# Moving all score masking to VectorE, the own-chunk value spread to ScalarE, and the last layernorm tile to GpSimd

A Trainium2 kernel in raw Bass, reviewed for correctness before it was run.

## The reference

~~~python
import numpy as np
import jax
import jax.numpy as jnp
def _softmax(x, axis=-1):
    return jax.nn.softmax(x, axis=axis)
def _gelu(x):
    return jax.nn.gelu(x, approximate=True)
def _silu(x):
    return jax.nn.silu(x)
def _sigmoid(x):
    return jax.nn.sigmoid(x)
def _layernorm(x, axis=-1, eps=1e-05):
    m = jnp.mean(x, axis=axis, keepdims=True)
    v = jnp.var(x, axis=axis, keepdims=True)
    return (x - m) / jnp.sqrt(v + eps)
def _scatter_add(tgt, idx, src, axis=0):
    return tgt.at[idx].add(src)
def _segment_sum(src, seg, n):
    return jax.ops.segment_sum(src, seg, n)
kernel_name = 'mk_prb_d1_jaxref_r8_52eec8'
def setup_inputs(seed: int=0):
    np.random.seed(seed)
    _w = jnp.asarray
    def _L0_attn_setup():
        import jax, jax.numpy as jnp
        import numpy as np
        D = 128
        H = 16
        DK = D // H
        CHUNK = 64
        EPS = 1e-05
        def _layernorm_noaffine(k):
            mu = jnp.mean(k, axis=-1, keepdims=True)
            var = jnp.mean((k - mu) ** 2, axis=-1, keepdims=True)
            return (k - mu) / jnp.sqrt(var + EPS)
        def _linear_attn(x, W_qkv, W_o):
            B, L, Dm = x.shape
            qkv = (x @ W_qkv).reshape(B, L, 3, H, DK)
            q, k, v = (qkv[:, :, 0], qkv[:, :, 1], qkv[:, :, 2])
            k = _layernorm_noaffine(k)
            nC = L // CHUNK
            to_chunks = lambda t: t.reshape(B, nC, CHUNK, H, DK).transpose(1, 0, 2, 3, 4)
            qc, kc, vc = (to_chunks(q), to_chunks(k), to_chunks(v))
            causal = jnp.tril(jnp.ones((CHUNK, CHUNK), dtype=bool))
            def step(S, chunk):
                q_c, k_c, v_c = chunk
                inter = jnp.einsum('bhde,bthe->bthd', S, q_c)
                scores = jnp.einsum('bthd,bshd->bhts', q_c, k_c)
                scores = jnp.where(causal, scores, 0.0)
                intra = jnp.einsum('bhts,bshd->bthd', scores, v_c)
                S = S + jnp.einsum('bthd,bthe->bhde', v_c, k_c)
                return (S, inter + intra)
            S0 = jnp.zeros((B, H, DK, DK), dtype=x.dtype)
            _, ys = jax.lax.scan(step, S0, (qc, kc, vc))
            y = ys.transpose(1, 0, 2, 3, 4).reshape(B, L, Dm)
            return y @ W_o
        key = jax.random.key(seed)
        k1, k2, k3 = jax.random.split(key, 3)
        x = jax.random.normal(k1, (4, 512, D), dtype=jnp.float32)
        W_qkv = jax.random.normal(k2, (D, 3 * D), dtype=jnp.float32) * 0.02
        W_o = jax.random.normal(k3, (D, D), dtype=jnp.float32) * 0.02
        return {'x': x, 'W_qkv': W_qkv, 'W_o': W_o}
    _L0_attn_in = _L0_attn_setup()
    def _L0_ffn_setup():
        import jax, jax.numpy as jnp
        import numpy as np
        E, D, F = (8, 128, 512)
        LN_EPS = 1e-05
        key = jax.random.key(seed)
        k = jax.random.split(key, 8)
        x = jax.random.normal(k[0], (4, 256, D), jnp.float32)
        centroids = jax.random.normal(k[1], (E, D), jnp.float32) * 0.1
        ln_g = jnp.ones((E, D), jnp.float32)
        ln_b = jnp.zeros((E, D), jnp.float32)
        w1 = jax.random.normal(k[2], (E, F, D), jnp.float32) * (1.0 / np.sqrt(D))
        b1 = jnp.zeros((E, F), jnp.float32)
        w2 = jax.random.normal(k[3], (E, D, F), jnp.float32) * (1.0 / np.sqrt(F))
        b2 = jnp.zeros((E, D), jnp.float32)
        return {'input_features': x, 'centroids': centroids, 'ln_g': ln_g, 'ln_b': ln_b, 'w1': w1, 'b1': b1, 'w2': w2, 'b2': b2}
    _L0_ffn_in = _L0_ffn_setup()
    _d = {'L0_attn_x': _L0_attn_in['x'], 'L0_attn_W_qkv': _L0_attn_in['W_qkv'], 'L0_attn_W_o': _L0_attn_in['W_o'], 'L0_ffn_centroids': _L0_ffn_in['centroids'], 'L0_ffn_ln_g': _L0_ffn_in['ln_g'], 'L0_ffn_ln_b': _L0_ffn_in['ln_b'], 'L0_ffn_w1': _L0_ffn_in['w1'], 'L0_ffn_b1': _L0_ffn_in['b1'], 'L0_ffn_w2': _L0_ffn_in['w2'], 'L0_ffn_b2': _L0_ffn_in['b2']}
    _x0 = _d['L0_attn_x']
    _d['L0_attn_x'] = jax.random.normal(jax.random.fold_in(jax.random.key(seed), 1), (8, 1024, 128), dtype=_x0.dtype)
    del _x0
    return _d
def reference(L0_attn_x, L0_attn_W_qkv, L0_attn_W_o, L0_ffn_centroids, L0_ffn_ln_g, L0_ffn_ln_b, L0_ffn_w1, L0_ffn_b1, L0_ffn_w2, L0_ffn_b2):
    def _L0_attn_ref(x, W_qkv, W_o):
        import jax, jax.numpy as jnp
        import numpy as np
        D = 128
        H = 16
        DK = D // H
        CHUNK = 64
        EPS = 1e-05
        def _layernorm_noaffine(k):
            mu = jnp.mean(k, axis=-1, keepdims=True)
            var = jnp.mean((k - mu) ** 2, axis=-1, keepdims=True)
            return (k - mu) / jnp.sqrt(var + EPS)
        def _linear_attn(x, W_qkv, W_o):
            B, L, Dm = x.shape
            qkv = (x @ W_qkv).reshape(B, L, 3, H, DK)
            q, k, v = (qkv[:, :, 0], qkv[:, :, 1], qkv[:, :, 2])
            k = _layernorm_noaffine(k)
            nC = L // CHUNK
            to_chunks = lambda t: t.reshape(B, nC, CHUNK, H, DK).transpose(1, 0, 2, 3, 4)
            qc, kc, vc = (to_chunks(q), to_chunks(k), to_chunks(v))
            causal = jnp.tril(jnp.ones((CHUNK, CHUNK), dtype=bool))
            def step(S, chunk):
                q_c, k_c, v_c = chunk
                inter = jnp.einsum('bhde,bthe->bthd', S, q_c)
                scores = jnp.einsum('bthd,bshd->bhts', q_c, k_c)
                scores = jnp.where(causal, scores, 0.0)
                intra = jnp.einsum('bhts,bshd->bthd', scores, v_c)
                S = S + jnp.einsum('bthd,bthe->bhde', v_c, k_c)
                return (S, inter + intra)
            S0 = jnp.zeros((B, H, DK, DK), dtype=x.dtype)
            _, ys = jax.lax.scan(step, S0, (qc, kc, vc))
            y = ys.transpose(1, 0, 2, 3, 4).reshape(B, L, Dm)
            return y @ W_o
        return _linear_attn(x, W_qkv, W_o)
    def _L0_ffn_ref(input_features, centroids, ln_g, ln_b, w1, b1, w2, b2):
        import jax, jax.numpy as jnp
        import numpy as np
        E, D, F = (8, 128, 512)
        LN_EPS = 1e-05
        x = input_features.reshape(-1, D)
        aff = jax.lax.stop_gradient(x) @ centroids.T
        assign = jnp.argmax(aff, axis=1)
        onehot = jax.nn.one_hot(assign, E, dtype=x.dtype)
        mu = jnp.mean(x, axis=-1, keepdims=True)
        var = jnp.mean((x - mu) ** 2, axis=-1, keepdims=True)
        xhat = (x - mu) * jax.lax.rsqrt(var + LN_EPS)
        xn = xhat[None, :, :] * ln_g[:, None, :] + ln_b[:, None, :]
        h = jax.nn.relu(jnp.einsum('etd,efd->etf', xn, w1) + b1[:, None, :])
        y = x[None, :, :] + jnp.einsum('etf,edf->etd', h, w2) + b2[:, None, :]
        alpha = jax.nn.sigmoid(x @ centroids.T)
        a = alpha.T[:, :, None]
        gated = a * y + (1.0 - a) * x[None, :, :]
        out = jnp.einsum('te,etd->td', onehot, gated)
        return out.reshape(input_features.shape)
    x = L0_attn_x
    xn = _layernorm(x, axis=-1)
    x = x + _L0_attn_ref(xn, L0_attn_W_qkv, L0_attn_W_o) + _L0_ffn_ref(xn, L0_ffn_centroids, L0_ffn_ln_g, L0_ffn_ln_b, L0_ffn_w1, L0_ffn_b1, L0_ffn_w2, L0_ffn_b2)
    return x
_drawn_inputs = setup_inputs
def setup_inputs(seed=0):
    import zlib
    import numpy as np
    out = dict(_drawn_inputs(seed))
    spreads = {'L0_ffn_ln_g': (1.0, 0.2),
     'L0_ffn_ln_b': (0.0, 0.364),
     'L0_ffn_b1': (0.0, 0.375),
     'L0_ffn_b2': (0.0, 0.271)}
    factors = {}
    for name, (base, spread) in spreads.items():
        noise = np.random.default_rng([zlib.crc32(name.encode()), seed]).standard_normal(out[name].shape)
        drawn = base * np.exp(spread * noise) if base else spread * noise
        out[name] = jnp.asarray(drawn.astype(out[name].dtype))
    for name, factor in factors.items():
        out[name] = (out[name] * factor).astype(out[name].dtype)
    return out
~~~

## The kernel before

This version passed the check below.

Parts that the change does not touch are left out, as marked.

~~~python
import concourse.bass as bass
from concourse import mybir
from contextlib import ExitStack
F32, BF16 = mybir.dt.float32, mybir.dt.bfloat16
I32, U32 = mybir.dt.int32, mybir.dt.uint32
ALU = mybir.AluOpType
ACT = mybir.ActivationFunctionType
AX = mybir.AxisListType.X
def reach(eng, sem, value):
    if value > 0:
        eng.wait_ge(sem, value)
def moe_attention_kernel(nc, x, w_qkv, w_o, centroids, ln_g, ln_b, w1, b1, w2, b2, out):
    B, L, D = x.shape
    E, F, _ = w1.shape
    P = 128
    H = 16
    DK = D // H
    NCH = L // P
    NT = B * NCH
    NTOK = B * L
    HALF = B // 2
    NQ = NT // HALF
    G = 4
    J = H // G
    FC = F // P
    NS = NT + E - 1
    ROW = D + 4
    RING = 8
    ROUNDS = (NS + RING - 1) // RING
    DEEP = 16
    EPS = 1e-5
    BATCH = G * HALF
    NB = NT // BATCH
    CH = 64
    NC = P // CH
    PAIRS = J // 2
    LATE = 9
    RT = 72
    assert RT >= NTOK // P + 1
    PAIR = 2
    NH = NT // PAIR
    ROUTED = LATE * HALF // PAIR
    STEPS = [(0, 0, B // 2), (0, B // 2, B)] + [(c, 0, B) for c in range(1, NCH)]
    RAW = 3
    x_v = x.rearrange("b (c p) d -> p c b d", p=P)
    slots_d = nc.dram_tensor("slots_d", ((E * RT + 1) * P, ROW), F32, kind="Internal").ap()
    out_v = out.rearrange("b (c p) d -> p c b d", p=P)
    slots_v = slots_d.rearrange("(k p) r -> p k r", p=P)
    out_rows = out.rearrange("b l d -> (b l) d")
    ctx = ExitStack()
    with ctx:
        def sb(name, shape, dt=F32):
            return ctx.enter_context(nc.sbuf_tensor(name, shape, dt))
        def sem(name):
            return ctx.enter_context(nc.semaphore(name))
        S = {}
        def s(name):
            if name not in S:
                S[name] = sem(name)
            return S[name]
        def bcast(v, axis, n):
            shape = list(v.shape)
            return v.unsqueeze(axis).to_broadcast(shape[:axis] + [n] + shape[axis:])
        WE = F + FC * D
# ... lines 65 to 79 left out
        NSM = E * FC + 3 * E
# ... lines 81 to 101 left out
        TW = NC * PAIRS * CH
        pr = sb("pr", [P, 2, G, PAIR * TW])
        y = sb("y", [P, 2, HALF * P])
        SW = J * DK
        GW = 64
# ... lines 107 to 153 left out
        BANK = 512
        sc = ctx.enter_context(nc.psum_tensor("sc", [P, G * BANK], F32))
        SC = [sc[:, g * BANK:(g + 1) * BANK] for g in range(G)]
        banks = [ctx.enter_context(nc.psum_tensor(f"bank{i}", [P, BANK], F32)) for i in range(4)]
        FA, FB, Y = banks[0], banks[1], banks[2:4]
        RANK = HALF * GW
        def own_columns(up, par, c):
            v = vz[CH * up:CH * (up + 1), par, c, 0, 0, 0, 2 * DK * up:2 * DK * up + DK]
            return bass.AP(tensor=vz, offset=v.offset,
                           ap=[[2 * NC * HALF * G * PAIRS * SW, CH], [PAIRS * SW, HALF * G], [SW + DK, PAIRS], [1, DK]])
        def values_of(up, c):
            return vp[CH * c:CH * (c + 1), :].rearrange("p (q j d) -> p q j d", j=J, d=DK)[:, :, 2 * up:2 * up + 2, :]
        def by_act(h):
            return 1 if h < ROUTED else 0
        def inner(k):
            return SC[2 + k % 2] if k else FA
        def out_early(n):
            return n % 2 == 1 and n < 9
        block = ctx.enter_context(nc.Block())
        def expert_registers(eng):
            return [eng.alloc_register(f"expert{j}") for j in range(RING + 4)]
        def load_experts(eng, regs, i):
            eng.load(regs, eid_i[0:1, RING * i:RING * i + RING + 4])
            return [eng.snap(r, min_val=0, max_val=E - 1) for r in regs]
        @block.sync
        def _(sp):
            def load_tokens(c):
                if c == 2:
                    sp.wait_ge(s("lnx_act"), 2)
                if c > 2:
                    sp.wait_ge(s("lnx_act"), c)
                    sp.wait_ge(s("lnx_pool"), 2 * (c - 2))
                if c >= 2:
                    sp.wait_ge(s("lnx_dve"), c)
                sp.dma_start(xin[:, c % 2, :, :], x_v[:, c, :, :]).then_inc(s(f"x_in{c + 1}"), 16)
            def load_resid(n):
                half = n % 2
                reach(sp, s(f"attn_out{half}"), 16 * (n // 2))
                sp.dma_start(res[:, half, :, :], x_v[:, n // 2, half * HALF:(half + 1) * HALF, :])\
                  .then_inc(s(f"resid_in{half}"), 16)
            def load_expert(e):
                reach(sp, s("w1_ps"), e - RAW + 1)
                reach(sp, s("w2_ps"), e - RAW + 1)
# ... lines 197 to 255 left out
            for a in range(2):
                sp.wait_ge(s(f"scattered{a}"), 16 * NT // 2)
            load_slots(0)
            store_quad(NQ - 2)
# ... lines 260 to 265 left out
        def _(pool):
            pool.memset(ident[:, :], 0.0).then_inc(s("pool_c"), 1)
            pool.memset(causal[:, :], 1.0).then_inc(s("pool_c"), 1)
            pool.memset(headmask[:, :], 1.0).then_inc(s("pool_c"), 1)
            pool.memset(ones_v[:, :], 1.0).then_inc(s("pool_c"), 1)
# ... lines 271 to 274 left out
            pool.affine_select(out=causal[:, :], in_=causal[:, :], compare_op=ALU.is_ge, fill=0.0, base=CH,
                               pattern=[[1, CH]], channel_multiplier=-1).then_inc(s("pool_m"), 1)
            hm = headmask[:, :].rearrange("p (h d) -> p h d", d=DK)
            pool.affine_select(out=hm, in_=hm, compare_op=ALU.is_ge, fill=0.0, base=0,
# ... lines 279 to 282 left out
            pool.affine_select(out=hm, in_=hm, compare_op=ALU.is_ge, fill=0.0, base=DK - 1,
                               pattern=[[DK, H], [0, DK]], channel_multiplier=-1).then_inc(s("pool_m"), 1)
            pool.affine_select(out=causal[0:CH, :], in_=causal[0:CH, :], compare_op=ALU.is_ge, fill=0.0, base=0,
                               pattern=[[1, CH]], channel_multiplier=-1).then_inc(s("pool_m"), 1)
            pool.iota(iot_i[:, :], [[1, NS]], base=0, channel_multiplier=0).then_inc(s("pool_m"), 1)
            pool.iota(id_i[:, :].rearrange("p (c b) -> p c b", b=B), [[P, NCH], [L, B]], base=0,
                      channel_multiplier=1).then_inc(s("pool_m"), 1)
            pool.iota(tail0_i[:, :], [[RT * P, E]], base=0, channel_multiplier=0).then_inc(s("pool_m"), 1)
            pool.wait_ge(s("zero_ready"), 1)
            pool.memset(empty[:, D + 2:D + 3].bitcast(I32), NTOK).then_inc(s("zero_ready"), 1)
            pool.wait_ge(s("pool_m"), 8)
            pool.wait_ge(s("lnx_dve"), 2)
            for c in range(NC):
                pool.memset(vz[:, 1, c, :, :, :, :], 0.0).then_inc(s("vz_zero1"), 1)
            pool.wait_ge(s("vz_zero1"), NC)
            sent = [0]
            def ln_norm(st, tiles):
                c = STEPS[st][0]
                pool.wait_ge(s("rstd_ready"), st + 1)
                for b in tiles:
                    t = c * B + b
                    last = pool.tensor_scalar(rows[:, t, 0:D], xin[:, c % 2, b, :], mv[:, t, 0:1], rstd[:, t:t + 1],
                                              ALU.subtract, ALU.mult)
                last.then_inc(s("lnx_pool"), 1)
            def values_own(n):
                pool.wait_ge(s("v_sb"), n + 1)
                reach(pool, s("av_ps"), 2 * (n - 1))
                if n == 0:
                    pool.wait_ge(s("vz_zero0"), NC)
                reach(pool, s("pr_even"), min(2 * n, ROUTED))
                for a in range(2):
                    reach(pool, s(f"scattered{a}"), 16 * ((sent[0] + 1 - a) // 2))
                pool.tensor_copy(own_columns(0, n % 2, 0), values_of(0, 0))
                pool.tensor_copy(own_columns(1, n % 2, 1), values_of(1, 1)).then_inc(s("vz_own"), 1)
                pool.wait_ge(s("vz_own"), n + 1)
            def mask_scores(h):
                pool.wait_ge(s("se_sb"), h + 1)
                pv = pr[:, h % 2, 0, :].rearrange("p (j t) -> p j t", t=CH)
                pool.tensor_tensor(pv, pv, bcast(causal[:, :], 1, PAIR * TW // CH), ALU.mult).then_inc(s("pr_even"), 1)
            def send_rows(count):
                for t in range(sent[0], min(NT, sent[0] + count)):
                    if t % BATCH == 0:
                        pool.wait_ge(s("route_done"), t // BATCH + 1)
                        pool.wait_ge(s("rows_done"), t // BATCH + 1)
                    pool.indirect_dma_start(slots_d, bass.IndirectOffsetOnAxis(ap=pos_i[:, t:t + 1], axis=0),
                                            rows[:, t, :], None, bounds_check=E * RT * P - 1, oob_is_err=False)\
                        .then_inc(s(f"scattered{t % 2}"), 16)
                    sent[0] = t + 1
            def opening(n):
                if n <= NCH - 1:
                    pool.wait_ge(s("xT_ps"), 2 * n + 2)
                else:
                    pool.wait_ge(s("w2_ps"), n - 7)
            def state_middle(n):
# ... lines 337 to 339 left out
                if n < 2:
                    pool.tensor_copy(smid[:, :, :], dstate[:, 0, :, :]).then_inc(s("smid_ready"), 1)
                else:
                    pool.tensor_tensor(smid[:, :, :], state[:, half * HALF:(half + 1) * HALF, :], dstate[:, 0, :, :],
                                       ALU.add).then_inc(s("smid_ready"), 1)
            def state_end(n):
                half = n % 2
                pool.wait_ge(s("dstb_sb"), n + 1)
                pool.wait_ge(s("smid_ready"), n + 1)
                reach(pool, s("intera_ps"), n - 1)
                pool.tensor_tensor(state[:, half * HALF:(half + 1) * HALF, :], smid[:, :, :], dstate[:, 1, :, :],
                                   ALU.add).then_inc(s("state_ready"), 1)
            values_own(0)
            for h in range(NH):
                n = h // 2
                if h % 2 == 0 and n >= 4:
                    opening(n)
                    send_rows(1)
                if h < ROUTED:
                    mask_scores(h)
                if h % 2 == 0:
                    if n < LATE:
                        state_middle(n)
                        state_end(n)
                    if n >= 4:
                        pool.wait_ge(s("av_ps"), h)
                        send_rows(1 if n + 1 < NCH else 2)
                    if n + 1 < NCH:
                        ln_norm(n + 2, range(4))
                        ln_norm(n + 2, (4,))
                elif n + 1 < NCH:
                    values_own(n + 1)
                    if n >= 3:
                        send_rows(1)
                else:
                    pool.wait_ge(s("av_ps"), h)
                    send_rows(3 if n < LATE else 4)
                    if n + 1 < LATE:
                        values_own(n + 1)
            assert sent[0] == NT
            for half in range(2):
                pool.wait_ge(s(f"attn_out{half}"), 16 * NCH)
            def scatter_out(k):
                a = k % DEEP
                pool.wait_ge(s("ye_ready"), k + 1)
                pool.indirect_dma_start(out_rows,
                                        bass.IndirectOffsetOnAxis(ap=xs[:, a, D + 2:D + 3].bitcast(U32), axis=0),
                                        ye[:, a, :], None, bounds_check=NTOK - 1, oob_is_err=False,
# ... lines 388 to 391 left out
        def _(act):
            def ln_root(st):
# ... lines 394 to 397 left out
                nc.scalar.activation(std[:, c % 2, lo:hi], mv[:, c * B + lo:c * B + hi, 1], ACT.Sqrt, bias=eps[:, 0:1])\
                    .then_inc(s("std_ready"), 1)
            def ln_norm(st, tiles):
                c = STEPS[st][0]
                act.wait_ge(s("nmr_ready"), st + 1)
# ... lines 403 to 407 left out
            def xT_copy(u, bank):
                act.wait_ge(s("xT_ps"), u + 1)
                nc.scalar.activation(xT[:, HALF * u:HALF * (u + 1), :],
                                     bank[:, :].rearrange("p (i t) -> p i t", t=P), ACT.Copy).then_inc(s("xT_sb"), 1)
            def affT_copy(b):
                act.wait_ge(s("affT_ps"), b + 1)
                reach(act, s("aff_ps"), b)
                nc.scalar.activation(affT[:, :], Y[0][:, :], ACT.Copy).then_inc(s("affT_sb"), 1)
            def q_expand(n, j):
                if j == 0:
# ... lines 418 to 423 left out
            def q_copy(n):
                reach(act, s("inter_ps"), n - 1)
                nc.scalar.activation(qT[:, n % 2, :], FA[:, :], ACT.Copy).then_inc(s("qT_sb"), 1)
            def k_square(n):
                act.wait_ge(s("kn_sb"), n + 1)
# ... lines 429 to 431 left out
                act.wait_ge(s("kvar_ready"), n + 1)
                reach(act, s("krs_ready"), n)
                nc.scalar.activation(kstd[:, :], kvar[:, :], ACT.Sqrt, scale=1.0 / DK, bias=eps[:, 0:1])\
                    .then_inc(s("kstd_ready"), 1)
            def second_root(b):
                act.wait_ge(s("var2_ready"), b + 1)
                tiles = slice(b * BATCH, (b + 1) * BATCH)
                nc.scalar.activation(tmp_nt2[:, tiles], tmp_nt[:, tiles], ACT.Sqrt, bias=eps[:, 0:1])\
                    .then_inc(s("std2_ready"), 1)
            def score_copy(h):
                act.wait_ge(s("sc_ps"), h + 1)
                reach(act, s("av_ps"), h - 1)
                nc.scalar.activation(pr[:, h % 2, 0, :], SC[0], ACT.Copy).then_inc(s("se_sb"), 1)
            def values_own(n):
                act.wait_ge(s("v_sb"), n + 1)
                reach(act, s("av_ps"), 2 * (n - 1))
                nc.scalar.activation(own_columns(0, n % 2, 0), values_of(0, 0), ACT.Copy)
                nc.scalar.activation(own_columns(1, n % 2, 1), values_of(1, 1), ACT.Copy).then_inc(s("vz_own"), 1)
            def values_across(n):
                act.wait_ge(s("v_sb"), n + 1)
                if n < 2:
                    act.wait_ge(s(f"vz_zero{n}"), NC)
                reach(act, s("av_ps"), 2 * (n - 1))
                nc.scalar.activation(own_columns(0, n % 2, 1), values_of(0, 1), ACT.Copy)
                nc.scalar.activation(own_columns(1, n % 2, 0), values_of(1, 0), ACT.Copy).then_inc(s("vz_across"), 1)
            def small_copy():
                act.wait_ge(s("small_ps"), 1)
                nc.scalar.activation(smallT[:, 0:NSM], Y[1][:, 0:NSM], ACT.Copy).then_inc(s("small_sb"), 1)
            def kT_copy(n):
                act.wait_ge(s("kT_ps"), n + 1)
                reach(act, s("sc_ps"), 2 * (n - 1))
                nc.scalar.activation(kT[:, n % 2, :], FB[:, :], ACT.Copy).then_inc(s("kT_sb"), 1)
            def kn_copy(n):
                act.wait_ge(s("kn_ps"), n + 1)
                reach(act, s("ds_ps"), n - 1)
                nc.scalar.activation(kn[:, n % 2, :], FB[:, :], ACT.Copy).then_inc(s("kn_sb"), 1)
            def y_copy(n):
                act.wait_ge(s("av_ps"), 2 * n + 2)
                reach(act, s("out_ps"), n - 1)
                nc.scalar.activation(y[:, n % 2, :], Y[n % 2][:, :], ACT.Copy).then_inc(s("y_sb"), 1)
            def w1_copy(e):
                act.wait_ge(s("w1_ps"), e + 1)
                nc.scalar.activation(wts[:, WE * e:WE * e + F], FA[:, :], ACT.Copy, scale=gT[:, e:e + 1])\
                    .then_inc(s("w1_sb"), 1)
            def w2_copy(e):
                act.wait_ge(s("w2_ps"), e + 1)
                act.wait_ge(s("v_ps"), 2 * e + 2)
                nc.scalar.activation(wts[:, WE * e + F:WE * (e + 1)], FB[:, :], ACT.Copy).then_inc(s("w2_sb"), 1)
            act.wait_ge(s("eps_ready"), 1)
            nc.scalar.activation(junk[:, :], eps[:, :], ACT.Sqrt)
            ln_root(0)
            ln_norm(0, (0, 1))
            ln_root(1)
            xT_copy(0, SC[0])
            ln_norm(1, (4, 5))
            act.wait_ge(s("masks_ready"), 1)
            for j in range(J):
                q_expand(0, j)
            k_square(0)
            xT_copy(1, Y[0])
            k_root(0)
            score_copy(0)
            q_copy(0)
            values_across(0)
            for h in range(NH):
                n = h // 2
                more = n + 1 < NQ
                norm = n + 1 < NCH
                if h and by_act(h):
                    score_copy(h)
                if h % 2 == 0:
                    if more:
                        kT_copy(n + 1)
                    if norm:
                        ln_root(n + 2)
                    if n:
                        y_copy(n - 1)
                    if more:
                        kn_copy(n + 1)
                        k_square(n + 1)
                    if norm:
                        ln_norm(n + 2, (5, 6))
                    if n in (2, 4, 6, 8):
                        second_root(n // 2 - 1)
                else:
                    if more:
                        q_expand(n + 1, 0)
                        k_root(n + 1)
                        for j in range(1, J):
                            q_expand(n + 1, j)
                    if n < 8 and n % 2 == 1:
                        affT_copy(n // 2)
                    if more:
                        q_copy(n + 1)
                    if more:
                        values_across(n + 1)
                    if more and n + 1 >= LATE:
                        values_own(n + 1)
                    if norm:
                        xT_copy(2 * n + 2, FA)
                        xT_copy(2 * n + 3, FB)
                    elif n - 7 < E:
                        w1_copy(n - 7)
                        w2_copy(n - 7)
                    if n == 0:
                        small_copy()
            def se_xT(k):
                act.wait_ge(s("sex_ps"), k + 1)
                reach(act, s("h_ps"), k - 1)
                nc.scalar.activation(xsT[:, k % 2, :], SC[k % 2][:, 0:P], ACT.Copy).then_inc(s("sex_sb"), 1)
            def se_xT_first():
                act.wait_ge(s("sex_ps"), 2)
                nc.scalar.activation(xsT[:, :, :], FB[:, 0:2 * P].rearrange("p (a t) -> p a t", t=P), ACT.Copy)\
                    .then_inc(s("sex_sb"), 2)
            def se_relu(k, e):
# ... lines 547 to 580 left out
        def _(dve):
# ... lines 582 to 599 left out
            for c in range(NC):
                nc.vector.memset(vz[:, 0, c, :, :, :, :], 0.0).then_inc(s("vz_zero0"), 1)
            def ln_stats(st, tiles):
                c, lo, hi = STEPS[st]
                dve.wait_ge(s(f"x_in{st}"), 16)
# ... lines 605 to 619 left out
            def ln_shift(st):
                c, lo, hi = STEPS[st]
                nc.vector.scalar_tensor_tensor(out=nmr[:, c * B + lo:c * B + hi], in0=mv[:, c * B + lo:c * B + hi, 0],
                                               scalar=-1.0, in1=rstd[:, c * B + lo:c * B + hi], op0=ALU.mult,
                                               op1=ALU.mult).then_inc(s("nmr_ready"), 1)
            def ln_norm(st, tiles):
                c = STEPS[st][0]
                for b in tiles:
                    t = c * B + b
                    last = nc.vector.tensor_scalar(rows[:, t, 0:D], xin[:, c % 2, b, :], mv[:, t, 0:1], rstd[:, t:t + 1],
                                                   ALU.subtract, ALU.mult)
                last.then_inc(s("lnx_dve"), 1)
            ln_stats(0, range(*STEPS[0][1:]))
            ln_moments(0)
# ... lines 634 to 644 left out
            link(nc.vector.tensor_scalar(tmp_nt[:, 0:H], tmp_nt[:, 0:H], 1.0 / DK, None, ALU.mult))
            nc.vector.tensor_tensor(wk, wk, bcast(tmp_nt[:, 0:H], 2, DK), ALU.subtract).then_inc(s("wqkv_ready"), 1)
            ln_inverse(1)
            ln_shift(1)
# ... lines 649 to 666 left out
            def v_scale(n, bank):
                dve.wait_ge(s("v_ps"), n + 1)
                dve.wait_ge(s("krs_ready"), n + 1)
                reach(dve, s("ds_ps"), n)
                reach(dve, s("vz_own"), n)
                reach(dve, s("vz_across"), n)
                nc.vector.tensor_tensor(vp[:, :].rearrange("p (q d) -> p q d", d=DK),
                                        bank[:, :].rearrange("p (q d) -> p q d", d=DK), bcast(krs[:, :], 2, DK),
                                        ALU.mult).then_inc(s("v_sb"), 1)
            def score_mask(h):
                dve.wait_ge(s("sc_ps"), h + 1)
                reach(dve, s("av_ps"), h - 1)
                a = by_act(h)
                nc.vector.tensor_tensor(pr[:, h % 2, a:G, :].rearrange("p g (j t) -> p (g j) t", t=CH),
                                        sc[:, a * BANK:G * BANK].rearrange("p (j t) -> p j t", t=CH),
                                        bcast(causal[:, :], 1, (G - a) * PAIR * TW // CH), ALU.mult).then_inc(s("so_sb"), 1)
            def dstate_first(n):
                dve.wait_ge(s("ds_ps"), n + 1)
                reach(dve, s("smid_ready"), n)
                nc.vector.tensor_tensor(dstate[:, 0, :, :], Y[n % 2][:, 0:HALF * GW].rearrange("p (i k) -> p i k", k=GW),
                                        bcast(smask[:, :], 1, HALF), ALU.mult).then_inc(s("dsta_sb"), 1)
            def dstate_second(n):
                reach(dve, s("state_ready"), n)
                nc.vector.tensor_tensor(dstate[:, 1, :, :], FA[:, 0:HALF * GW].rearrange("p (i k) -> p i k", k=GW),
                                        bcast(smask[:, :], 1, HALF), ALU.mult).then_inc(s("dstb_sb"), 1)
            def state_steps(n):
                st = state[:, (n % 2) * HALF:(n % 2 + 1) * HALF, :]
# ... lines 694 to 758 left out
            def second_rstd(b):
                tiles = slice(b * BATCH, (b + 1) * BATCH)
                dve.wait_ge(s("std2_ready"), b + 1)
                nc.vector.reciprocal(rows[:, tiles, D], tmp_nt2[:, tiles]).then_inc(s("rows_done"), 1)
            def ranks(b):
                dve.wait_ge(s("rank_ps"), b + 1)
                if b == NB - 1:
                    link(nc.vector.tensor_scalar(cnt_i[:, :], FA[:, RANK + BATCH * E:RANK + BATCH * E + E], float(P - 1), None, ALU.add))
                nc.vector.tensor_tensor(rank[:, :, :], FA[:, RANK:RANK + BATCH * E].rearrange("p (t e) -> p t e", e=E),
                                        ohb[:, b * BATCH:(b + 1) * BATCH, :], ALU.mult).then_inc(s("rank_sb"), 1)
            def places(b):
                tiles = slice(b * BATCH, (b + 1) * BATCH)
                dve.wait_ge(s("rank_sb"), b + 1)
                link(nc.vector.tensor_reduce(out=top[:, tiles], in_=rank[:, :, :], axis=AX, op=ALU.add))
                nc.vector.tensor_copy(pos_i[:, tiles], top[:, tiles]).then_inc(s("route_done"), 1)
            def tiles_of_experts():
                nc.vector.scalar_tensor_tensor(out=tail_i[:, :], in0=cnt_i[:, :], scalar=float(1 - P), in1=tail0_i[:, :],
# ... lines 776 to 801 left out
            def se_shift(k, e):
# ... lines 803 to 805 left out
                nc.vector.scalar_tensor_tensor(out=yb[:, k % 2, :], in0=b2b[:, e, :], scalar=xs[:, a, D + 1:D + 2],
                                               in1=xs[:, a, 0:D], op0=ALU.mult, op1=ALU.add).then_inc(s("yb_ready"), 1)
            def se_result(k):
                a = k % DEEP
# ... lines 810 to 826 left out
            for h in range(NH):
                n = h // 2
                more = n + 1 < NQ
                norm = n + 1 < NCH
                stat = n + 2 < NCH
                if h % 2 == 0:
                    score_mask(h)
                    dstate_first(n)
                    dstate_second(n)
                    if n in (3, 5, 7, 9):
                        ranks(n // 2 - 1)
                    if n >= LATE:
                        state_steps(n)
                    if norm:
                        ln_inverse(n + 2)
                        ln_shift(n + 2)
                        ln_norm(n + 2, (7,))
                    if stat:
                        ln_stats(n + 3, range(4))
                    if n in (2, 4, 6, 8):
                        second_norm(n // 2 - 1)
                        choose(n // 2 - 1)
                    if n in (3, 5, 7, 9):
                        places(n // 2 - 1)
                    if n == LATE:
                        tiles_of_experts()
                    if n == LATE + 1:
                        experts_of_slots()
                    if n and out_early(n):
                        result(n - 1)
                    if n >= 8:
# ... lines 858 to 887 left out
            result(NQ - 1)
            dve.wait_ge(s("sc_ps"), NH)
            dve.wait_ge(s("b2_in"), 16)
            for i in range(ROUNDS):
# ... lines 892 to 904 left out
        def _(pe):
            mm = nc.tensor.matmul
            pe.wait_ge(s("ident_ready"), 1)
            def keep_busy(count):
                for _ in range(count):
                    nc.tensor.transpose(SC[3][:, 0:P], ident[:, :], ident[:, :])
            keep_busy(22)
            def small_transpose():
                pe.wait_ge(s("small_in"), 64)
                nc.tensor.transpose(Y[1][:, 0:NSM], small[:, :], ident[0:NSM, 0:NSM]).then_inc(s("small_ps"), 1)
            def x_transpose(u, bank):
                pe.wait_ge(s("lnx_act") if u < 2 else s("lnx_pool"), u + 1 if u < 2 else u - 1)
                if u >= 2 and u % 2:
                    pe.wait_ge(s("lnx_act"), u // 2 + 2)
                if u < 2 or u % 2:
                    pe.wait_ge(s("lnx_dve"), u + 1 if u < 2 else u // 2 + 2)
                for i in range(HALF):
                    last = nc.tensor.transpose(bank[:, i * P:(i + 1) * P], rows[:, HALF * u + i, 0:D], ident[:, :])
                last.then_inc(s("xT_ps"), 1)
            def affinities(b):
                n = 2 * b + 1
                pe.wait_ge(s("res_ready"), n)
                pe.wait_ge(s("xT_sb"), HALF * (b + 1))
                pe.wait_ge(s("small_sb"), 2)
                for g in range(G):
# ... lines 930 to 938 left out
            def first_left(n):
                pe.wait_ge(s("xT_sb") if n + 1 < NCH else s("w1_sb"), 2 * n + 3 if n + 1 < NCH else n - 6)
            def second_left(n):
                pe.wait_ge(s("xT_sb") if n + 1 < NCH else s("w2_sb"), 2 * n + 4 if n + 1 < NCH else n - 6)
            def q_project(n):
                if n:
# ... lines 945 to 977 left out
            def state_step(n):
                pe.wait_ge(s("kn_sb"), n + 1)
                pe.wait_ge(s("v_sb"), n + 1)
                bank_y_free(n)
                if n == 0:
                    pe.wait_ge(s("qT_sb"), 1)
                    pe.wait_ge(s("xT_sb"), 2)
                else:
                    first_left(n - 1)
                if n == 1:
# ... lines 988 to 990 left out
                for i in range(HALF):
                    for a in range(P // GW):
                        for c, bank in ((0, Y[n % 2]), (1, FA)):
                            r, k = slice(CH * c, CH * (c + 1)), slice(i * D + GW * a, i * D + GW * (a + 1))
                            last = mm(bank[GW * a:GW * (a + 1), i * GW:(i + 1) * GW], kn[r, n % 2, k], vp[r, k], start=True,
                                      stop=True)
                last.then_inc(s("ds_ps"), 1)
            def scores(h):
                n = h // 2
                if h % 2 == 0:
                    pe.wait_ge(s("kT_sb"), n + 1)
                    pe.wait_ge(s("qx_sb"), n + 1)
                reach(pe, s("se_sb"), min(h, ROUTED))
                reach(pe, s("so_sb"), h)
                for b in range(PAIR):
                    i = h % 2 * PAIR + b
                    for c in range(NC):
                        tok = slice(i * P + CH * c, i * P + CH * (c + 1))
                        at = b * TW + c * PAIRS * CH
                        for up in range(2):
                            for g in range(G):
                                r = slice(SW * g, SW * (g + 1))
                                last = mm(SC[g][CH * up:CH * (up + 1), at:at + PAIRS * CH],
                                          kT[r, n % 2, tok], qx[r, n % 2, i, 2 * up:2 * up + 2, CH * c:CH * (c + 1)],
                                          start=True, stop=True)
                last.then_inc(s("sc_ps"), 1)
            def bank_y_free(n):
                reach(pe, s("res_ready"), n - 1)
                if n % 2 == 0 and 2 <= n <= 8:
                    pe.wait_ge(s("aff_sb"), n // 2)
            def inter_first(n):
                half = n % 2
                if n >= 2:
# ... lines 1024 to 1026 left out
                    for i in range(HALF):
                        for a in range(P // GW):
                            r = slice(GW * a, GW * (a + 1))
                            last = mm(Y[half][r, i * P:i * P + CH], state[r, half * HALF + i, :],
                                      qT[r, half, i * P:i * P + CH], start=(i == 0), stop=False)
                    last.then_inc(s("intera_ps"), 1)
            def inter_second(n):
# ... lines 1034 to 1036 left out
                for i in range(HALF):
                    for a in range(P // GW):
                        r = slice(GW * a, GW * (a + 1))
                        last = mm(Y[half][r, i * P + CH:(i + 1) * P], smid[r, i, :], qT[r, half, i * P + CH:(i + 1) * P],
                                  start=False, stop=False)
                last.then_inc(s("inter_ps"), 1)
            def products(h):
                n = h // 2
                half = n % 2
                if h % 2 == 0:
                    pe.wait_ge(s("dsta_sb"), n + 1)
                    pe.wait_ge(s("vz_own"), n + 1)
                    pe.wait_ge(s("vz_across"), n + 1)
                pe.wait_ge(s("pr_even"), min(h + 1, ROUTED))
                pe.wait_ge(s("so_sb"), h + 1)
                for b in range(PAIR):
                    i = h % 2 * PAIR + b
                    for c in range(NC):
                        for p in range(PAIRS):
                            for g in range(G):
                                k = b * TW + (c * PAIRS + p) * CH
                                last = mm(Y[half][SW * g:SW * (g + 1), i * P + CH * c:i * P + CH * (c + 1)],
                                          vz[:, half, c, i, g, p, :], pr[:, h % 2, g, k:k + CH],
                                          start=(n < 2 and i == 0 and c == 0 and p == 0),
                                          stop=(i == HALF - 1 and c == NC - 1 and p == PAIRS - 1))
                last.then_inc(s("av_ps"), 1)
            def output(n):
                pe.wait_ge(s("y_sb"), n + 1)
# ... lines 1065 to 1089 left out
            for h in range(NH):
# ... lines 1091 to 1107 left out
                else:
# ... lines 1109 to 1122 left out
                    if more:
                        pe.wait_ge(s("v_sb"), n + 2)
                    if norm:
                        x_transpose(2 * n + 3, FB)
# ... lines 1127 to 1150 left out
                              ws[:, k % 3, F + c * D:F + (c + 1) * D], start=(c == 0), stop=(c == FC - 1))
                last.then_inc(s("d_ps"), 1)
            pe.wait_ge(s("w2_sb"), E)
            se_trans(0)
            se_trans(1)
            pe.wait_ge(s("w1_sb"), E)
            pe.wait_ge(s("dstb_sb"), NQ)
            se_up(0)
            products(NH - 1)
            pe.wait_ge(s("se_sb"), ROUTED)
            se_up(1)
            output(NQ - 1)
            for k in range(NS):
                if k > 1:
                    se_up(k)
                if k + 2 < NS:
                    se_trans(k + 2)
                if k:
                    se_down(k - 1)
            se_down(NS - 1)
_INS = ["L0_attn_x", "L0_attn_W_qkv", "L0_attn_W_o", "L0_ffn_centroids", "L0_ffn_ln_g", "L0_ffn_ln_b", "L0_ffn_w1",
        "L0_ffn_b1", "L0_ffn_w2", "L0_ffn_b2"]
def kernel(**inputs):
# ... lines 1174 to 1179 left out
    for name in _INS:
        a = _np.ascontiguousarray(inputs[name])
        arrays[f"in_{name}_dram"] = a
        args.append(nc.dram_tensor(f"in_{name}_dram", a.shape, _mybir.dt.from_np(a.dtype), kind="ExternalInput").ap())
    args.append(nc.dram_tensor("out_dram", inputs["L0_attn_x"].shape, _mybir.dt.from_np(_np.dtype("float32")),
# ... lines 1185 to 1189 left out
~~~

## The change

The change simplifies how the attention half is divided among the engines. VectorE now masks all four score banks straight out of PSUM for every half step, so the ScalarE copy and GpSimd multiply of bank 0 go away. ScalarE spreads both the own and the across values into `vz` for every quad. GpSimd, freed of those jobs, takes layernorm tiles 0–4 and 7 of each later chunk in three pieces around the state update, and sends three rows in each odd half step from n = 3.

~~~diff
--- before.py
+++ after.py
@@ -38,9 +38,8 @@
     RT = 72
     assert RT >= NTOK // P + 1
     PAIR = 2
     NH = NT // PAIR
-    ROUTED = LATE * HALF // PAIR
     STEPS = [(0, 0, B // 2), (0, B // 2, B)] + [(c, 0, B) for c in range(1, NCH)]
     RAW = 3
     x_v = x.rearrange("b (c p) d -> p c b d", p=P)
     slots_d = nc.dram_tensor("slots_d", ((E * RT + 1) * P, ROW), F32, kind="Internal").ap()
@@ -162,10 +161,8 @@
             return bass.AP(tensor=vz, offset=v.offset,
                            ap=[[2 * NC * HALF * G * PAIRS * SW, CH], [PAIRS * SW, HALF * G], [SW + DK, PAIRS], [1, DK]])
         def values_of(up, c):
             return vp[CH * c:CH * (c + 1), :].rearrange("p (q j d) -> p q j d", j=J, d=DK)[:, :, 2 * up:2 * up + 2, :]
-        def by_act(h):
-            return 1 if h < ROUTED else 0
         def inner(k):
             return SC[2 + k % 2] if k else FA
         def out_early(n):
             return n % 2 == 1 and n < 9
@@ -179,13 +176,12 @@
         def _(sp):
             def load_tokens(c):
                 if c == 2:
                     sp.wait_ge(s("lnx_act"), 2)
+                    sp.wait_ge(s("lnx_dve"), 2)
                 if c > 2:
                     sp.wait_ge(s("lnx_act"), c)
                     sp.wait_ge(s("lnx_pool"), 2 * (c - 2))
-                if c >= 2:
-                    sp.wait_ge(s("lnx_dve"), c)
                 sp.dma_start(xin[:, c % 2, :, :], x_v[:, c, :, :]).then_inc(s(f"x_in{c + 1}"), 16)
             def load_resid(n):
                 half = n % 2
                 reach(sp, s(f"attn_out{half}"), 16 * (n // 2))
@@ -293,33 +289,18 @@
             pool.wait_ge(s("pool_m"), 8)
             pool.wait_ge(s("lnx_dve"), 2)
             for c in range(NC):
                 pool.memset(vz[:, 1, c, :, :, :, :], 0.0).then_inc(s("vz_zero1"), 1)
-            pool.wait_ge(s("vz_zero1"), NC)
             sent = [0]
             def ln_norm(st, tiles):
                 c = STEPS[st][0]
                 pool.wait_ge(s("rstd_ready"), st + 1)
                 for b in tiles:
                     t = c * B + b
                     last = pool.tensor_scalar(rows[:, t, 0:D], xin[:, c % 2, b, :], mv[:, t, 0:1], rstd[:, t:t + 1],
                                               ALU.subtract, ALU.mult)
-                last.then_inc(s("lnx_pool"), 1)
-            def values_own(n):
-                pool.wait_ge(s("v_sb"), n + 1)
-                reach(pool, s("av_ps"), 2 * (n - 1))
-                if n == 0:
-                    pool.wait_ge(s("vz_zero0"), NC)
-                reach(pool, s("pr_even"), min(2 * n, ROUTED))
-                for a in range(2):
-                    reach(pool, s(f"scattered{a}"), 16 * ((sent[0] + 1 - a) // 2))
-                pool.tensor_copy(own_columns(0, n % 2, 0), values_of(0, 0))
-                pool.tensor_copy(own_columns(1, n % 2, 1), values_of(1, 1)).then_inc(s("vz_own"), 1)
-                pool.wait_ge(s("vz_own"), n + 1)
-            def mask_scores(h):
-                pool.wait_ge(s("se_sb"), h + 1)
-                pv = pr[:, h % 2, 0, :].rearrange("p (j t) -> p j t", t=CH)
-                pool.tensor_tensor(pv, pv, bcast(causal[:, :], 1, PAIR * TW // CH), ALU.mult).then_inc(s("pr_even"), 1)
+                if tiles[-1] in (3, 7):
+                    last.then_inc(s("lnx_pool"), 1)
             def send_rows(count):
                 for t in range(sent[0], min(NT, sent[0] + count)):
                     if t % BATCH == 0:
                         pool.wait_ge(s("route_done"), t // BATCH + 1)
@@ -348,35 +329,29 @@
                 pool.wait_ge(s("smid_ready"), n + 1)
                 reach(pool, s("intera_ps"), n - 1)
                 pool.tensor_tensor(state[:, half * HALF:(half + 1) * HALF, :], smid[:, :, :], dstate[:, 1, :, :],
                                    ALU.add).then_inc(s("state_ready"), 1)
-            values_own(0)
             for h in range(NH):
                 n = h // 2
-                if h % 2 == 0 and n >= 4:
-                    opening(n)
-                    send_rows(1)
-                if h < ROUTED:
-                    mask_scores(h)
+                norm = n + 1 < NCH
                 if h % 2 == 0:
+                    if n >= 4:
+                        opening(n)
+                        send_rows(1)
+                    if norm:
+                        ln_norm(n + 2, (0, 1))
                     if n < LATE:
                         state_middle(n)
                         state_end(n)
                     if n >= 4:
                         pool.wait_ge(s("av_ps"), h)
-                        send_rows(1 if n + 1 < NCH else 2)
-                    if n + 1 < NCH:
-                        ln_norm(n + 2, range(4))
-                        ln_norm(n + 2, (4,))
-                elif n + 1 < NCH:
-                    values_own(n + 1)
-                    if n >= 3:
-                        send_rows(1)
-                else:
+                        send_rows(1 if norm else 2)
+                    if norm:
+                        ln_norm(n + 2, (2, 3))
+                        ln_norm(n + 2, (4, 7))
+                elif n >= 3:
                     pool.wait_ge(s("av_ps"), h)
-                    send_rows(3 if n < LATE else 4)
-                    if n + 1 < LATE:
-                        values_own(n + 1)
+                    send_rows(3)
             assert sent[0] == NT
             for half in range(2):
                 pool.wait_ge(s(f"attn_out{half}"), 16 * NCH)
             def scatter_out(k):
@@ -437,14 +412,12 @@
                 act.wait_ge(s("var2_ready"), b + 1)
                 tiles = slice(b * BATCH, (b + 1) * BATCH)
                 nc.scalar.activation(tmp_nt2[:, tiles], tmp_nt[:, tiles], ACT.Sqrt, bias=eps[:, 0:1])\
                     .then_inc(s("std2_ready"), 1)
-            def score_copy(h):
-                act.wait_ge(s("sc_ps"), h + 1)
-                reach(act, s("av_ps"), h - 1)
-                nc.scalar.activation(pr[:, h % 2, 0, :], SC[0], ACT.Copy).then_inc(s("se_sb"), 1)
             def values_own(n):
                 act.wait_ge(s("v_sb"), n + 1)
+                if n < 2:
+                    act.wait_ge(s(f"vz_zero{n}"), NC)
                 reach(act, s("av_ps"), 2 * (n - 1))
                 nc.scalar.activation(own_columns(0, n % 2, 0), values_of(0, 0), ACT.Copy)
                 nc.scalar.activation(own_columns(1, n % 2, 1), values_of(1, 1), ACT.Copy).then_inc(s("vz_own"), 1)
             def values_across(n):
@@ -489,17 +462,15 @@
                 q_expand(0, j)
             k_square(0)
             xT_copy(1, Y[0])
             k_root(0)
-            score_copy(0)
             q_copy(0)
             values_across(0)
+            values_own(0)
             for h in range(NH):
                 n = h // 2
                 more = n + 1 < NQ
                 norm = n + 1 < NCH
-                if h and by_act(h):
-                    score_copy(h)
                 if h % 2 == 0:
                     if more:
                         kT_copy(n + 1)
                     if norm:
@@ -524,9 +495,8 @@
                     if more:
                         q_copy(n + 1)
                     if more:
                         values_across(n + 1)
-                    if more and n + 1 >= LATE:
                         values_own(n + 1)
                     if norm:
                         xT_copy(2 * n + 2, FA)
                         xT_copy(2 * n + 3, FB)
@@ -675,12 +645,11 @@
                                         ALU.mult).then_inc(s("v_sb"), 1)
             def score_mask(h):
                 dve.wait_ge(s("sc_ps"), h + 1)
                 reach(dve, s("av_ps"), h - 1)
-                a = by_act(h)
-                nc.vector.tensor_tensor(pr[:, h % 2, a:G, :].rearrange("p g (j t) -> p (g j) t", t=CH),
-                                        sc[:, a * BANK:G * BANK].rearrange("p (j t) -> p j t", t=CH),
-                                        bcast(causal[:, :], 1, (G - a) * PAIR * TW // CH), ALU.mult).then_inc(s("so_sb"), 1)
+                nc.vector.tensor_tensor(pr[:, h % 2, :, :].rearrange("p g (j t) -> p (g j) t", t=CH),
+                                        sc[:, :].rearrange("p (j t) -> p j t", t=CH),
+                                        bcast(causal[:, :], 1, G * PAIR * TW // CH), ALU.mult).then_inc(s("so_sb"), 1)
             def dstate_first(n):
                 dve.wait_ge(s("ds_ps"), n + 1)
                 reach(dve, s("smid_ready"), n)
                 nc.vector.tensor_tensor(dstate[:, 0, :, :], Y[n % 2][:, 0:HALF * GW].rearrange("p (i k) -> p i k", k=GW),
@@ -839,9 +808,8 @@
                         state_steps(n)
                     if norm:
                         ln_inverse(n + 2)
                         ln_shift(n + 2)
-                        ln_norm(n + 2, (7,))
                     if stat:
                         ln_stats(n + 3, range(4))
                     if n in (2, 4, 6, 8):
                         second_norm(n // 2 - 1)
@@ -915,10 +883,10 @@
             def x_transpose(u, bank):
                 pe.wait_ge(s("lnx_act") if u < 2 else s("lnx_pool"), u + 1 if u < 2 else u - 1)
                 if u >= 2 and u % 2:
                     pe.wait_ge(s("lnx_act"), u // 2 + 2)
-                if u < 2 or u % 2:
-                    pe.wait_ge(s("lnx_dve"), u + 1 if u < 2 else u // 2 + 2)
+                if u < 2:
+                    pe.wait_ge(s("lnx_dve"), u + 1)
                 for i in range(HALF):
                     last = nc.tensor.transpose(bank[:, i * P:(i + 1) * P], rows[:, HALF * u + i, 0:D], ident[:, :])
                 last.then_inc(s("xT_ps"), 1)
             def affinities(b):
@@ -999,9 +967,8 @@
                 n = h // 2
                 if h % 2 == 0:
                     pe.wait_ge(s("kT_sb"), n + 1)
                     pe.wait_ge(s("qx_sb"), n + 1)
-                reach(pe, s("se_sb"), min(h, ROUTED))
                 reach(pe, s("so_sb"), h)
                 for b in range(PAIR):
                     i = h % 2 * PAIR + b
                     for c in range(NC):
@@ -1046,9 +1013,8 @@
                 if h % 2 == 0:
                     pe.wait_ge(s("dsta_sb"), n + 1)
                     pe.wait_ge(s("vz_own"), n + 1)
                     pe.wait_ge(s("vz_across"), n + 1)
-                pe.wait_ge(s("pr_even"), min(h + 1, ROUTED))
                 pe.wait_ge(s("so_sb"), h + 1)
                 for b in range(PAIR):
                     i = h % 2 * PAIR + b
                     for c in range(NC):
@@ -1156,9 +1122,8 @@
             pe.wait_ge(s("w1_sb"), E)
             pe.wait_ge(s("dstb_sb"), NQ)
             se_up(0)
             products(NH - 1)
-            pe.wait_ge(s("se_sb"), ROUTED)
             se_up(1)
             output(NQ - 1)
             for k in range(NS):
                 if k > 1:
~~~

## The check

The check is the build for the chip, then a run in the instruction-level simulator with its race detector on. The run must end, and the outputs must be finite and agree with the reference within bounds. The ways it can end:

A. it passes
B. a data race: two accesses to the same memory (SBUF, PSUM or DRAM) that nothing orders, a PSUM bank conflict among them
C. a semaphore race: a wait that different increments can meet, or an increment or clear that is not ordered with a wait and can change what the wait sees
D. deadlock or hang: instructions wait on each other for ever, whether the build finds the cycle, the simulator stops, or the run times out
E. NaN or inf turns up in an output or on the way
F. wrong values: finite, but they differ from the reference by more than the check allows
G. a read of memory that was never written or still holds another tile's data, or an access out of bounds
H. the build refuses the kernel: no space, an operand or instruction that the hardware rules do not allow, or a check of the builder such as low-precision accumulation
I. the chip stops the program with an error

## The review, before the run

**Scores and `pr`.** `score_mask` now covers `pr[:, h % 2, :, :]` and `sc[:, :]`, viewed as 32 blocks of 64, with causal broadcast 4·512/64 = 32 times. The old code already ran this shape for h ≥ 18 (`a = 0`).
- The only reader of the scores in SC is now VectorE, and `reach(pe, s("so_sb"), h)` in `scores` holds the next write.
- `products` waits `so_sb` h+1, which covers all four groups. Reuse of `pr` is held by `av_ps` h-1.
- The dropped `se_sb` wait before `se_up(1)` is covered by `so_sb` 32 inside `products(NH - 1)`.

**`vz` and `vp`.** ScalarE calls `values_own` once in the prologue and then under `if more`, so `vz_own` reaches 16 from one engine.
- For n < 2 it waits `vz_zero{n}` at NC = 2, so the removed GpSimd wait on `vz_zero1` has no remaining user.
- Reuse of a parity waits `av_ps` 2(n-1), which covers both products of quad n-2.
- `v_scale` still waits `vz_own` and `vz_across` at n before overwriting `vp`.

**`lnx_pool`.** Pieces (0,1), (2,3), (4,7) give increments only where `tiles[-1] in (3, 7)`, so two per step as before.
- u=2 waits 1, which covers tiles 0–3 because GpSimd finishes in order. u=3 waits 2 and `lnx_act` 3, covering 4, 7 and 5, 6.
- `load_tokens(c)` for c > 2 waits `lnx_act` c and `lnx_pool` 2(c-2), which is step c-1, the last user of that `xin` half. VectorE's statistics reads are ordered through `rstd_ready`, which GpSimd waited on.
- c = 2 keeps `lnx_dve` 2 for the tiles VectorE normalises in chunk 0.

**Row sending.** Odd n from 3 to 15 give 39, even n 4–6 give 6, and even n 7–15 give 27. The capacity of 72 covers 64, so the assert holds. Tile 16 falls at h=13, 32 at h=18 and 48 at h=24. `places` runs at h=10, 14 and 18 for those batches, so no wait looks ahead. The final SP wait is for the full 512 on each semaphore.

**Least trusted place.** `ln_norm(n + 2, (0, 1))` now stands before `state_middle(n)`. It waits `rstd_ready` n+3, hence `ln_inverse(n+2)`, ScalarE `ln_root(n+2)`, `kT_copy(n+1)` and TensorE's k projection. If TensorE ran `inter_second(n)` (which must wait for this quad's `smid`) before that projection, the four engines would lock.
- The main TensorE order is left out, but the flags help. `products` starts a bank for n < 2, while `inter_second` uses `start=False`. The Trainium skill's PSUM page says a first matmul clears the bits of the whole bank in its quadrants, so `inter_second` has to follow `products(2n)`.
- ScalarE takes `kT_copy(n+1)` before `y_copy(n-1)`, which needs only `products(2n-1)`. The projection therefore belongs to the even half step, ahead of `products(2n)`. No cycle follows.
- `ranks` also precedes `ln_inverse` at n = 3 and 5. Its FA columns start just past the state columns, which suggests its matmuls are issued beside `state_step`, before the inter terms.
- `dstate_second(n)` needs only `state_ready` n, from the previous quad.

**GpSimd on itself.** The self-wait on `vz_own` is gone. `state_middle(n)` overwrites `smid`, which `state_end(n-1)` read. For n ≤ 7 the chain through `lnx_pool`, the x transposes and `state_step` still orders them. For n = 8 the visible code leaves in-order execution on one engine, a write after a read over the same partitions, which should be accepted. The read of `state` is ordered through `dstate_second(n-1)` and `dsta_sb`.

**Numerics.** The same fp32 subtract and multiply is used for tile 7, and the mask product is unchanged. There is no new uninitialised read: all 512 columns of each bank are written by `scores`.

Chances: A 77%, B 7%, C 2%, D 8%, E 1%, F 2%, G 1%, H 1%, I 1%.

Forecast: A

## The result

The version failed with a data race.

~~~text
RaceCondition: Single-core race (core 0)
WRITE(smid) without proper synchronization with prior op READ(smid) which is Pool instruction #99, but this WRITE is only synchronized with Pool instructions through #98.
Prior Instruction I-1028 :  PL TensorTensor wait:S[intera_ps]>=6 out=[dt.float32@state_set+256:[[512, 128], [1, 256]]] in=[dt.float32@smid_set:[[256, 128], [1, 256]], dt.float32@dstate_set+256:[[512, 128], [1, 256]]] op=AluOpType.add  update:S[state_ready]++1
Current Instruction I-1052 :  PL TensorTensor wait:S[inter_ps]>=8 out=[dt.float32@smid_set:[[256, 128], [1, 256]]] in=[dt.float32@state_set:[[512, 128], [1, 256]], dt.float32@dstate_set:[[512, 128], [1, 256]]] op=AluOpType.add  update:S[smid_ready]++1
~~~

## The repair

A later version passed the same check. Against the failing version:

~~~diff
--- before.py
+++ after.py
@@ -312,18 +312,19 @@
             def opening(n):
                 if n <= NCH - 1:
                     pool.wait_ge(s("xT_ps"), 2 * n + 2)
                 else:
                     pool.wait_ge(s("w2_ps"), n - 7)
             def state_middle(n):
                 half = n % 2
                 pool.wait_ge(s("dsta_sb"), n + 1)
                 reach(pool, s("inter_ps"), n)
+                reach(pool, s("state_ready"), n)
                 if n < 2:
                     pool.tensor_copy(smid[:, :, :], dstate[:, 0, :, :]).then_inc(s("smid_ready"), 1)
                 else:
                     pool.tensor_tensor(smid[:, :, :], state[:, half * HALF:(half + 1) * HALF, :], dstate[:, 0, :, :],
                                        ALU.add).then_inc(s("smid_ready"), 1)
             def state_end(n):
                 half = n % 2
                 pool.wait_ge(s("dstb_sb"), n + 1)
                 pool.wait_ge(s("smid_ready"), n + 1)
~~~

## Why

**The pair in the message.** Both instructions are GpSimd adds.
- The prior one waits `intera_ps` >= 6 and raises `state_ready`. In `state_end(n)` that wait is `reach(pool, s("intera_ps"), n - 1)`, so n = 7. The output at `state_set+256` agrees, since it is the half for odd n.
- The current one waits `inter_ps` >= 8 and raises `smid_ready`. In `state_middle(n)` that wait is `reach(pool, s("inter_ps"), n)`, so n = 8.

So `state_end(7)` reads `smid`, `state_middle(8)` overwrites it, and nothing the detector credits makes the second wait for the first.

**Why n = 1 to 7 are ordered.** `state_end(n-1)` is followed on GpSimd by `ln_norm(n + 1, (2, 3))`, which raises `lnx_pool` to 2n-1. The x transpose for u = 2n waits for that value. ScalarE's copy then raises `xT_sb` to 2n+1, and `state_step(n)` waits for it in `first_left(n - 1)`. From there `ds_ps` and `dsta_sb` lead back to the first wait of `state_middle(n)`.

**Why n = 8 is not.** With NCH = 1024/128 = 8, `norm` is false at n = 7, so no `ln_norm` follows `state_end(7)`. `first_left(7)` waits for `w1_sb` >= 1 instead, which nothing printed ties to GpSimd work after `state_end(7)`. In the printed code the waits of `state_middle(8)` then reach back as follows:
- `dsta_sb` 9 comes from `dstate_first(8)`, which waits `smid_ready` 8, that is `state_middle(7)`.
- `inter_ps` 8 is raised by quad 7's inter product, `inter_second(7)`, and nothing visible ties it to `state_end(7)`.
- `dstate_second(8)` does wait `state_ready` 8, but it comes after `dstate_first(8)` has raised `dsta_sb`.

In the GpSimd code `state_middle(7)` stands directly before `state_end(7)`. That fits "through #98" against a prior instruction #99.

**What the change took away.** Before, the odd half step of n = 7 ended with `values_own(n + 1)`, because 8 < `LATE`. Inside it, `reach(pool, s("pr_even"), min(2 * n, ROUTED))` waited for 16, the mask multiply of h = 15. Then `pool.wait_ge(s("vz_own"), n + 1)` waited for GpSimd's own copy. Both producers follow `state_end(7)` on the same engine, so waiting for them covered its read. The change moved the copies to ScalarE and the multiply to VectorE, and those waits went too.

**The repair.** The one added line, `reach(pool, s("state_ready"), n)` in `state_middle`, waits at n = 8 for the eighth increment. That is the one `state_end(7)` makes on completion. It names the reader itself and holds for every n from 1 to 8, whatever other work lies between. It cannot lock on GpSimd, because `state_end(n-1)` stands earlier there. In the detector's terms it is a real ordering and not a suppression.

**Not settled.** No run separates which removed wait carried the order in the version before; the `scattered` waits went as well. The tool's numbering is not shown, so #98 as `state_middle(7)` is an inference. Part of TensorE's program is left out, though the message shows that it gave no ordering here.

## On a chip

Harm on a chip looks unlikely. By the Trainium skill's GPSIMD Engine Reference each core serves its own 16 partitions and starts the next instruction once its share of the last is done, and both instructions cover the same 128 partitions of `smid`, so each core would read its rows before rewriting them. This rests on that page and the printed access patterns; no chip run is shown.

## The review in hindsight

The review found the exact place and then excused it: "For n = 8 the visible code leaves in-order execution on one engine, a write after a read over the same partitions, which should be accepted." It assumed, without checking, that the detector takes program order on GpSimd as ordering.

The code argued otherwise. `state_end` waits for `smid_ready` at n + 1, which the same engine has just raised in `state_middle`, and the old `values_own` ended with `pool.wait_ge(s("vz_own"), n + 1)` on its own copy. Self-waits like these suggest that the kernel does not leave such pairs to program order, though the one on `smid_ready` guards a read after a write.

The review even noted "The self-wait on `vz_own` is gone" and named the chain correctly for n ≤ 7. The forecast should have followed the one trip left without a wait, yet B got 7%. The concern it ranked first, a four-engine lock around `ln_norm(n + 2, (0, 1))`, was not what the run reported.

## What to carry to other kernels

When work moves off an engine, list every wait that leaves with it, including waits on the engine's own semaphores. For each, ask which later buffer reuse on that engine it also ordered. Check write-after-read pairs on one GpSimd queue trip by trip, above all on the first trip after a conditional chain such as `norm` ends. The detector here did not accept program order alone, so wait on the semaphore that the reader itself raises.
